# Reordering of the attention pipeline: key projection, its high/low split, last-tile turn, projection and score matmuls across PE, ACT and DVE

A Trainium2 kernel in raw Bass, reviewed for correctness before it was run.

## The reference

~~~python
import numpy as np
import jax
import jax.numpy as jnp
def _softmax(x, axis=-1):
    return jax.nn.softmax(x, axis=axis)
def _gelu(x):
    return jax.nn.gelu(x, approximate=True)
def _silu(x):
    return jax.nn.silu(x)
def _sigmoid(x):
    return jax.nn.sigmoid(x)
def _layernorm(x, axis=-1, eps=1e-05):
    m = jnp.mean(x, axis=axis, keepdims=True)
    v = jnp.var(x, axis=axis, keepdims=True)
    return (x - m) / jnp.sqrt(v + eps)
def _scatter_add(tgt, idx, src, axis=0):
    return tgt.at[idx].add(src)
def _segment_sum(src, seg, n):
    return jax.ops.segment_sum(src, seg, n)
kernel_name = 'mk_xattn_ffn_d1_seqx_r8_05dd63'
def setup_inputs(seed: int=0):
    np.random.seed(seed)
    _w = jnp.asarray
    def _rec_inputs():
        import jax
        import jax.numpy as jnp
        _rk = jax.random.key(seed)
        x = 0.002226 + 0.9996 * jax.random.normal(jax.random.fold_in(_rk, 1), (4, 256, 128), jnp.float32)
        _lenS = 256 - jax.random.randint(jax.random.fold_in(_rk, 7), (4,), 0, max(1, 256 // 4) + 1, jnp.int32)
        _lenS2 = 256 - jax.random.randint(jax.random.fold_in(_rk, 8), (4,), 0, max(1, 256 // 4) + 1, jnp.int32)
        _ctx_1024P = jax.random.normal(jax.random.fold_in(_rk, 11), (4, 16, 128), jnp.float32)
        _ctx_1024c = jax.random.dirichlet(jax.random.fold_in(_rk, 511), 0.3 * jnp.ones((16,), jnp.float32), (4, 256))
        _ctx_1024t = jnp.einsum('bsk,bkd->bsd', _ctx_1024c, _ctx_1024P)
        _ctx_1024t = _ctx_1024t * jax.lax.rsqrt(jnp.mean(jnp.square(_ctx_1024t)) + 1e-12) * 0.953939
        ctx_1024 = -0.000125008 + 0.999885 * (_ctx_1024t + 0.3 * jax.random.normal(jax.random.fold_in(_rk, 611), (4, 256, 128), jnp.float32))
        _validS = jnp.arange(256)[None, :] < _lenS[:, None]
        _validS2 = jnp.arange(256)[None, :] < _lenS2[:, None]
        _causal = jnp.tril(jnp.ones((256, 256), dtype=bool))
        mask_BxS2_bf1 = jnp.ones((4, 256), dtype=bool)
        return (x, ctx_1024, mask_BxS2_bf1)
    x, ctx_1024, mask_BxS2_bf1 = _rec_inputs()
    def _L0_xattn_setup():
        import jax, jax.numpy as jnp
        import numpy as np
        DIM = 128
        HEADS = 16
        DIM_HEAD = 64
        INNER = HEADS * DIM_HEAD
        EPS = 1e-05
        def layer_norm(x, gamma, beta):
            mu = jnp.mean(x, axis=-1, keepdims=True)
            var = jnp.var(x, axis=-1, keepdims=True)
            return (x - mu) * jax.lax.rsqrt(var + EPS) * gamma + beta
        key = jax.random.key(seed)
        ks = jax.random.split(key, 8)
        b, n, m = (8, 512, 64)
        x = jax.random.normal(ks[0], (b, n, DIM), dtype=jnp.float32)
        latents = jax.random.normal(ks[1], (b, m, DIM), dtype=jnp.float32)
        mask = jnp.ones((b, n), dtype=bool)
        s = 0.02
        Wq = jax.random.normal(ks[2], (DIM, INNER), dtype=jnp.float32) * s
        Wkv = jax.random.normal(ks[3], (DIM, 2 * INNER), dtype=jnp.float32) * s
        Wout = jax.random.normal(ks[4], (INNER, DIM), dtype=jnp.float32) * s
        g_x = jnp.ones((DIM,), jnp.float32)
        b_x = jnp.zeros((DIM,), jnp.float32)
        g_l = jnp.ones((DIM,), jnp.float32)
        b_l = jnp.zeros((DIM,), jnp.float32)
        g_o = jnp.ones((DIM,), jnp.float32)
        b_o = jnp.zeros((DIM,), jnp.float32)
        return {'x': x, 'latents': latents, 'mask': mask, 'g_x': g_x, 'b_x': b_x, 'g_l': g_l, 'b_l': b_l, 'Wq': Wq, 'Wkv': Wkv, 'Wout': Wout, 'g_o': g_o, 'b_o': b_o}
    _L0_xattn_all = _L0_xattn_setup()
    _L0_xattn_in = {k: v for k, v in _L0_xattn_all.items() if k in ('g_x', 'b_x', 'g_l', 'b_l', 'Wq', 'Wkv', 'Wout', 'g_o', 'b_o')}
    del _L0_xattn_all
    def _L0_ffn_setup():
        import jax, jax.numpy as jnp
        import numpy as np
        TOP_K = 8
        key = jax.random.key(seed)
        ks = jax.random.split(key, 6)
        B, S, D, F, E = (2, 128, 128, 64, 64)
        x = jax.random.normal(ks[0], (B, S, D), dtype=jnp.float32)
        centroids = jax.random.normal(ks[1], (E, D), dtype=jnp.float32) * 0.05
        expert_biases = jnp.zeros((E,), dtype=jnp.float32)
        Ws_up = jax.random.normal(ks[2], (D, F), dtype=jnp.float32) / np.sqrt(D)
        Ws_down = jax.random.normal(ks[3], (F, D), dtype=jnp.float32) / np.sqrt(F)
        W_up = jax.random.normal(ks[4], (E, D, F), dtype=jnp.float32) / np.sqrt(D)
        W_down = jax.random.normal(ks[5], (E, F, D), dtype=jnp.float32) / np.sqrt(F)
        return {'x': x, 'centroids': centroids, 'expert_biases': expert_biases, 'Ws_up': Ws_up, 'Ws_down': Ws_down, 'W_up': W_up, 'W_down': W_down}
    _L0_ffn_all = _L0_ffn_setup()
    _L0_ffn_in = {k: v for k, v in _L0_ffn_all.items() if k in ('centroids', 'expert_biases', 'Ws_up', 'Ws_down', 'W_up', 'W_down')}
    del _L0_ffn_all
    return {'x': x, 'ctx_1024': ctx_1024, 'mask_BxS2_bf1': mask_BxS2_bf1, 'L0_xattn_g_x': _L0_xattn_in['g_x'], 'L0_xattn_b_x': _L0_xattn_in['b_x'], 'L0_xattn_g_l': _L0_xattn_in['g_l'], 'L0_xattn_b_l': _L0_xattn_in['b_l'], 'L0_xattn_Wq': _L0_xattn_in['Wq'], 'L0_xattn_Wkv': _L0_xattn_in['Wkv'], 'L0_xattn_Wout': _L0_xattn_in['Wout'], 'L0_xattn_g_o': _L0_xattn_in['g_o'], 'L0_xattn_b_o': _L0_xattn_in['b_o'], 'L0_ffn_centroids': _L0_ffn_in['centroids'], 'L0_ffn_expert_biases': _L0_ffn_in['expert_biases'], 'L0_ffn_Ws_up': _L0_ffn_in['Ws_up'], 'L0_ffn_Ws_down': _L0_ffn_in['Ws_down'], 'L0_ffn_W_up': _L0_ffn_in['W_up'], 'L0_ffn_W_down': _L0_ffn_in['W_down']}
def reference(x, ctx_1024, mask_BxS2_bf1, L0_xattn_g_x, L0_xattn_b_x, L0_xattn_g_l, L0_xattn_b_l, L0_xattn_Wq, L0_xattn_Wkv, L0_xattn_Wout, L0_xattn_g_o, L0_xattn_b_o, L0_ffn_centroids, L0_ffn_expert_biases, L0_ffn_Ws_up, L0_ffn_Ws_down, L0_ffn_W_up, L0_ffn_W_down):
    import jax
    import jax.numpy as jnp
    def _L0_xattn_ref(x, latents, mask, g_x, b_x, g_l, b_l, Wq, Wkv, Wout, g_o, b_o):
        import jax, jax.numpy as jnp
        import numpy as np
        DIM = 128
        HEADS = 16
        DIM_HEAD = 64
        INNER = HEADS * DIM_HEAD
        EPS = 1e-05
        def layer_norm(x, gamma, beta):
            mu = jnp.mean(x, axis=-1, keepdims=True)
            var = jnp.var(x, axis=-1, keepdims=True)
            return (x - mu) * jax.lax.rsqrt(var + EPS) * gamma + beta
        scale = DIM_HEAD ** (-0.5)
        xn = layer_norm(x, g_x, b_x)
        ln = layer_norm(latents, g_l, b_l)
        b, m = (ln.shape[0], ln.shape[1])
        q = jnp.einsum('bnd,de->bne', ln, Wq)
        kv_in = jnp.concatenate([xn, ln], axis=1)
        kv = jnp.einsum('bnd,de->bne', kv_in, Wkv)
        k, v = jnp.split(kv, 2, axis=-1)
        def split_heads(t):
            return t.reshape(t.shape[0], t.shape[1], HEADS, DIM_HEAD).transpose(0, 2, 1, 3)
        q, k, v = (split_heads(q), split_heads(k), split_heads(v))
        q = q * scale
        sim = jnp.einsum('bhid,bhjd->bhij', q, k)
        full_mask = jnp.concatenate([mask, jnp.ones((b, m), dtype=bool)], axis=1)
        max_neg = -jnp.finfo(sim.dtype).max
        sim = jnp.where(full_mask[:, None, None, :], sim, max_neg)
        attn = jax.nn.softmax(sim, axis=-1)
        out = jnp.einsum('bhij,bhjd->bhid', attn, v)
        out = out.transpose(0, 2, 1, 3).reshape(b, m, INNER)
        out = jnp.einsum('bne,ed->bnd', out, Wout)
        return layer_norm(out, g_o, b_o)
    def _L0_ffn_ref(x, centroids, expert_biases, Ws_up, Ws_down, W_up, W_down):
        import jax, jax.numpy as jnp
        import numpy as np
        TOP_K = 8
        B, S, D = x.shape
        E = centroids.shape[0]
        T = B * S
        xf = x.reshape(T, D)
        shared = jax.nn.silu(xf @ Ws_up) @ Ws_down
        aff = xf @ centroids.T
        biased = aff + expert_biases
        _, idx = jax.lax.top_k(biased, TOP_K)
        sel = jnp.take_along_axis(aff, idx, axis=1)
        w = jax.nn.sigmoid(sel)
        w = w / (jnp.sum(w, axis=-1, keepdims=True) + 1e-08)
        cw = jnp.zeros((T, E), dtype=x.dtype).at[jnp.arange(T)[:, None], idx].add(w)
        h = jax.nn.silu(jnp.einsum('td,edf->etf', xf, W_up))
        y = jnp.einsum('etf,efd->etd', h, W_down)
        routed = jnp.einsum('etd,te->td', y, cw)
        return (shared + routed).reshape(B, S, D)
    x = x + _L0_xattn_ref(ctx_1024, _layernorm(x, axis=-1), mask_BxS2_bf1, L0_xattn_g_x, L0_xattn_b_x, L0_xattn_g_l, L0_xattn_b_l, L0_xattn_Wq, L0_xattn_Wkv, L0_xattn_Wout, L0_xattn_g_o, L0_xattn_b_o)
    x = x + _L0_ffn_ref(_layernorm(x, axis=-1), L0_ffn_centroids, L0_ffn_expert_biases, L0_ffn_Ws_up, L0_ffn_Ws_down, L0_ffn_W_up, L0_ffn_W_down)
    return x
_drawn_inputs = setup_inputs
def setup_inputs(seed=0):
    import zlib
    import numpy as np
    out = dict(_drawn_inputs(seed))
    spreads = {'L0_xattn_g_x': (1.0, 0.2),
     'L0_xattn_b_x': (0.0, 0.1),
     'L0_xattn_g_l': (1.0, 0.568),
     'L0_xattn_b_l': (0.0, 0.1),
     'L0_xattn_g_o': (1.0, 0.2),
     'L0_xattn_b_o': (0.0, 0.1),
     'L0_ffn_expert_biases': (0.0, 0.1)}
    factors = {}
    for name, (base, spread) in spreads.items():
        noise = np.random.default_rng([zlib.crc32(name.encode()), seed]).standard_normal(out[name].shape)
        drawn = base * np.exp(spread * noise) if base else spread * noise
        out[name] = jnp.asarray(drawn.astype(out[name].dtype))
    for name, factor in factors.items():
        out[name] = (out[name] * factor).astype(out[name].dtype)
    return out
~~~

## The kernel before

This version passed the check below.

Parts that the change does not touch are left out, as marked.

~~~python
import math
from contextlib import ExitStack
import concourse.bass as bass
from concourse import mybir
F32 = mybir.dt.float32
F32R = mybir.dt.float32r
F16 = mybir.dt.float16
U8 = mybir.dt.uint8
I32 = mybir.dt.int32
ALU = mybir.AluOpType
ACT = mybir.ActivationFunctionType
AX_X = mybir.AxisListType.X
P = 128
EPS = 1e-5
COMBINE_EPS = 1e-8
TOP_K = 8
MASKED = -1e30
LEAST = -3.0e38
RANGE16 = 4096.0
LN_RANGE16 = math.log(RANGE16)
def xattn_moe(nc, x, ctx_in, mask, g_x, b_x, g_l, b_l, wq, wkv, wout, g_o, b_o,
              centroids, expert_biases, ws_up, ws_down, w_up, w_down, out):
    B, S, D = x.shape
    T = B * S
    NT = T // P
    KEYS = 2 * S
    KT = KEYS // P
    QT = S // P
    DH = 64
    INNER = wq.shape[1]
    PAIRS = INNER // (2 * DH)
    SCALE = DH ** -0.5
    E, _, FF = w_up.shape
    FT = E * FF // P
    TILES = 2 * QT
    LEAD = 6
    assert D == P and TILES == 4 and KEYS == 512 and NT == 8 and LEAD % 2 == 0
    stack = ExitStack()
    with stack:
        def sem(name):
            return stack.enter_context(nc.semaphore(name))
# ... lines 42 to 100 left out
        over = -(-(h_end - raw_base) // (P * 4))
        assert over <= FT - LEAD and h_base + T * 4 <= v_end
        (outT,), _ = lay(h_base, [("outT", [P, T], F32)])
        (yT, y_out, last_hi, last_lo, last_wd_hi, last_wd_lo), last_end = lay(h_base, [
# ... lines 105 to 108 left out
        LAST = FT - LEAD
        UNDER = -(-(last_end - h_base) // (T * 4))
        assert UNDER + LEAD < LAST
        SCRATCH = 10
# ... lines 113 to 116 left out
        ])
        assert SCRATCH <= FT - LEAD and end3 <= raw_base
        (sel16, h_hi, h_lo, cwT16, wd_hi, wd_lo, wu_hi, wu_lo, wsu_hi, wsu_lo, xf_hi, xf_lo), end3 = lay(step_base, [
            ("sel16", [P, E, FF], F16), ("h_hi", [P, 2, T], F32R), ("h_lo", [P, 2, T], F32R),
# ... lines 121 to 126 left out
        ps = stack.enter_context(nc.psum_tensor("ps", [P, 8, 512], F32))
        OUT_BANK, K_BANK, SCORE_BANK, TURN_BANK, AV_BANK, Q_BANK = 0, 1, 2, 5, 6, 7
        SCORE_BANKS = 3
        DMA_TILES = TILES - 1
        LAST_TILE = TILES - 1
        STEPS = PAIRS * B
        U_BANK, CW_BANK, Y_BANK = 2, 6, 0
        def step(i):
            return i // (STEPS // 2), i % (STEPS // 2) // 2, 2 * (i // (STEPS // 2)) + i % 2
        def score_bank(i, t):
            return SCORE_BANK + (i * TILES + t) % SCORE_BANKS
# ... lines 138 to 141 left out
        CHUNKS = 2 * B * KT
        between = {1: ["t2"], 3: ["t3"], 9: ["k0"], 10: ["q0"], 12: ["k1"], 14: ["s0"], 15: ["b0"], 16: ["x0", "x1"], 17: ["s1"],
                   18: ["b2"], 20: ["x2"], 22: ["x3"]}
        OPENING = [item for n in range(CHUNKS) for item in [f"v{n}"] + between.get(n, [])]
        OPENING = [(item.rstrip("0123456789"), int(item.lstrip("vtkqsxb"))) for item in OPENING]
        CLOSING = LAST - 10
# ... lines 148 to 157 left out
        for what, tile, half in closing:
            if what == "spread":
                closing_low.append(("weigh", tile))
            elif what == "down" and half == 0:
                if tile + 1 < LAST:
                    closing_low.append(("low", tile + 1))
# ... lines 164 to 218 left out
        def _(sp):
# ... lines 220 to 240 left out
            def turn_p(i, t):
                sp.wait_ge(s_plo, i * DMA_TILES + t + 1)
                if t == 0 and i >= 2:
                    sp.wait_ge(s_av, i - 1)
                sp.dma_start_transpose(pT[:, i % 2, t % 2, :, t // 2, :],
                                       p16[:, t, :, :].rearrange("p a k -> p (a k)")).then_inc(s_turned[t], 16)
            def load_late():
                sp.wait_ge(s_av, STEPS // 2)
                sp.dma_start(x_res[:, :, :], x.rearrange("b (q p) d -> p (b q) d", p=P)).then_inc(s_late, 16)
                sp.dma_start(go_row[:, :], row(g_o).broadcast_to([P, P])).then_inc(s_late, 16)
# ... lines 251 to 254 left out
                sp.dma_start(wsd[:, :], ws_down).then_inc(s_late, 16)
            for i in range(STEPS):
                for t in range(DMA_TILES):
                    turn_p(i, t)
                if i == STEPS // 2 + 4:
                    load_late()
                if i % B == 2:
# ... lines 262 to 270 left out
        LATE = 16 * 7
        @block.gpsimd
        def _(pool):
# ... lines 274 to 304 left out
            def split(i, t):
# ... lines 306 to 310 left out
                pool.tensor_tensor(p16[:, t, 1, :], prob[:, t, :], p16[:, t, 0, :], ALU.subtract).then_inc(s_plo, 1)
            for i in range(STEPS):
                for t in range(DMA_TILES):
                    split(i, t)
            pool.wait_ge(s_late, LATE)
            pool.tensor_tensor(x_res[:, :, :], x_res[:, :, :],
                               bo_row[:, :].unsqueeze(1).broadcast_to([P, NT, P]), ALU.add).then_inc(s_xres, 1)
            pool.wait_ge(s_wout, STEPS)
            pool.tensor_copy(wsu_hi[:, :], wsu[:, :]).then_inc(s_sw, 1)
            pool.tensor_copy(wsd_hi[:, :], wsd[:, :]).then_inc(s_sw, 1)
# ... lines 321 to 364 left out
        def _(act):
# ... lines 366 to 386 left out
                                   scale=cols[:, 2 * part:2 * part + 1]).then_inc(s_kvT, 1)
            act.wait_ge(s_pool, 9)
            act.activation(tmp[:, 1, 0:1], ident[:, 0:1], ACT.Sqrt).then_inc(s_table, 1)
            act.wait_ge(s_wv, 16)
            act.activation(wv_hi[:, :], wkv_s[:, INNER:2 * INNER], ACT.Copy).then_inc(s_wvhi, 1)
            act.activation(squares[:, :], wkv_s[:, INNER:2 * INNER], ACT.Square,
                           accum_out=range_v[:, 0:1]).then_inc(s_squares, 1)
            root(0)
            act.wait_ge(s_wk, 16)
            act.activation(wk_hi[:, :], wkv_s[:, 0:INNER], ACT.Copy).then_inc(s_wkhi, 1)
            normalise_context(0)
            normalise_context(1)
            act.wait_ge(s_cols, 64)
            act.wait_ge(s_squares, 1)
            act.activation(squares[:, 0:4], cols[:, :], ACT.Square, accum_out=range_v[:, 1:2]).then_inc(s_squares, 1)
            evac_tokens(0)
            root(1)
            evac_tokens(1)
            normalise_context(2)
            normalise_context(3)
            act.wait_ge(s_wq, 16)
            act.activation(wq_hi[:, :], wq_s[:, :], ACT.Copy).then_inc(s_wqhi, 1)
            def exp(i, t):
                act.wait_ge(s_bias, i * 2 + t // 2 + 1)
                if i and t < DMA_TILES:
                    act.wait_ge(s_plo, (i - 1) * DMA_TILES + t + 1)
                elif i:
                    act.wait_ge(s_lastT, i)
                if i >= 2 and t == 0:
                    act.wait_ge(s_rinv, i - 1)
                act.activation(prob[:, t, :], sc[:, t, :], ACT.Exp, bias=p_bias[:, t:t + 1],
                               scale=-1.0, accum_out=p_sum[:, i % 2, t:t + 1]).then_inc(s_exp, 1)
            def shift_range(i, t):
                act.wait_ge(s_masked, i * TILES + t + 2)
                if i:
                    act.wait_ge(s_exp, (i - 1) * TILES + t + 2)
                act.activation(p_bias[:, t:t + 2], neg_max[:, t:t + 2], ACT.Identity, bias=ln_range[:, 0:1])\
                    .then_inc(s_bias, 1)
            def last_high(i):
                act.wait_ge(s_lastT, i + 1)
                if i >= 2:
                    act.wait_ge(s_av, i - 1)
                act.activation(pT[:, i % 2, LAST_TILE % 2, 0:KT, LAST_TILE // 2, :],
                               ps[:, TURN_BANK, :].rearrange("p (j c) -> p j c", j=KT), ACT.Copy).then_inc(s_lastThi, 1)
            def k_high(i):
                act.wait_ge(s_k, i + 1)
                act.activation(k_hi[:, i % 2, :], ps[:, K_BANK, :], ACT.Copy).then_inc(s_khi, 1)
            def q_high(j):
                act.wait_ge(s_q, j + 1)
                act.activation(q_hi[:, j % 2, :], ps[:, Q_BANK, :], ACT.Copy).then_inc(s_qhi, 1)
            for what, n in OPENING:
                if what == "v":
                    if n == 0:
                        act.wait_ge(s_range, 3)
                    act.wait_ge(s_v, n + 1)
                    act.activation(v16[:, n // 2, 0, n % 2 * 512:(n % 2 + 1) * 512], ps[:, v_bank(n), :], ACT.Copy,
                                   scale=range_v[:, 6:7]).then_inc(s_vhi, 1)
                elif what == "t":
                    evac_tokens(n)
                elif what == "k":
                    k_high(n)
                elif what == "q":
                    q_high(n)
                elif what == "b":
                    shift_range(0, n)
                elif what == "x":
                    exp(0, n)
            def evac_out(half):
                act.wait_ge(s_wout, STEPS // 2 * (half + 1))
                act.activation(outT[:, half * 512:(half + 1) * 512], ps[:, OUT_BANK, :], ACT.Copy)\
                    .then_inc(s_outT, 1)
            def root2(n, last):
                act.wait_ge(s_var2, last + 1)
                cut = slice(4 * n, 4 * last + 4)
                act.activation(rs[:, cut], tmp[:, 0, cut], ACT.Sqrt).then_inc(s_std2, 1)
            for i in range(1, STEPS):
                if i == STEPS // 2 + 3:
                    evac_out(0)
                if i + 1 < STEPS:
                    k_high(i + 1)
                    if i % 2 == 1:
                        q_high((i + 1) // 2)
                shift_range(i, 0)
                exp(i, 0)
                exp(i, 1)
                last_high(i - 1)
                shift_range(i, 2)
                exp(i, 2)
                exp(i, 3)
            last_high(STEPS - 1)
            act.activation(cols[:, 0:1], ident[:, 0:1], ACT.Sqrt).then_inc(s_table, 1)
            root2(0, 0)
            evac_out(1)
            root2(1, 2)
            def fill_selector(half):
                cut = slice(half * E // 2, (half + 1) * E // 2)
                act.activation(sel16[:, cut, :], pick16[:, cut].unsqueeze(2).broadcast_to([P, E // 2, FF]),
                               ACT.Copy).then_inc(s_sel, 1)
            act.wait_ge(s_pick, 3)
            fill_selector(0)
            def evac_xf(half):
                act.wait_ge(s_xhT, half + 1)
                act.activation(xfT[:, half * 512:(half + 1) * 512], ps[:, 4 + half, :], ACT.Copy)\
                    .then_inc(s_xfT, 1)
            def xf_high(half):
                act.wait_ge(s_xfT, half + 1)
                act.activation(xf_hi[:, half * 512:(half + 1) * 512], xfT[:, half * 512:(half + 1) * 512],
                               ACT.Copy).then_inc(s_xfhi, 1)
            act.wait_ge(s_shift2, 1)
            for j in range(4):
                ins = act.activation(xh[:, j, :], x1[:, j, :], ACT.Identity, bias=shift[:, j:j + 1],
                                     scale=rs[:, 4 + j:5 + j])
            ins.then_inc(s_xh, 1)
            evac_xf(0)
            xf_high(0)
            fill_selector(1)
            root2(3, 3)
            evac_xf(1)
            xf_high(1)
            act.wait_ge(s_biased, 2)
            act.activation(gate[:, :, :].rearrange("p (a j) e -> p a (j e)", a=2), ps[:, 6:8, 0:4 * E],
                           ACT.Sigmoid).then_inc(s_sigmoid, 1)
            def shared_silu():
                act.wait_ge(s_su, 1)
                act.activation(hs[:, :].rearrange("p (a c) -> p a c", a=2), ps[0:FF, Y_BANK:Y_BANK + 2, :],
                               ACT.Silu).then_inc(s_ssilu, 1)
            def shared_high():
                act.wait_ge(s_ssilu, 1)
                act.activation(h_hi[0:FF, 1, :], hs[:, :], ACT.Copy).then_inc(s_shi, 1)
            def silu(f, u):
                act.wait_ge(s_u, f + 1)
                act.activation(h_all[:, bass.ds(f * T, T)].rearrange("p (a c) -> p a c", a=2),
                               ps[:, U_BANK + 2 * u:U_BANK + 2 * u + 2, :], ACT.Silu).then_inc(s_silu, 1)
            def h_high(f, u, guard=True):
                act.wait_ge(s_h, f + 1)
                if guard:
                    act.wait_ge(s_down, f - 1)
                act.activation(h_hi[:, u, :], h_all[:, bass.ds(f * T, T)], ACT.Copy).then_inc(s_hhi, 1)
            for f in range(LEAD - 1):
                silu(f, f % 2)
                if f == 1:
                    shared_silu()
                if f == 2:
                    shared_high()
            h_high(0, 0, guard=False)
            silu(LEAD - 1, 1)
            act.wait_ge(s_sd, 1)
            h_high(1, 1, guard=False)
            silu(LEAD, 0)
            h_high(2, 0)
            silu(LEAD + 1, 1)
            with act.Fori(1, LAST // 2 - 1) as i:
                h_high(i * 2 + 1, 1)
                silu(i * 2 + LEAD, 0)
                h_high(i * 2 + 2, 0)
                silu(i * 2 + (LEAD + 1), 1)
            h_high(LAST - 1, 1)
            silu(FT - 2, 0)
            for f in range(LAST, FT):
                act.wait_ge(s_h, f + 1)
                if f == LAST:
# ... lines 548 to 554 left out
        def _(pe):
            def three(o, a_hi, a_lo, b_hi, b_lo, start=True, stop=True):
                skip = not (start and stop)
                pe.matmul(o, a_hi, b_hi, start=start, stop=False, skip_group_check=skip)
                pe.matmul(o, a_hi, b_lo, start=False, stop=False, skip_group_check=skip)
# ... lines 560 to 571 left out
            transpose_tokens(1)
            def keys(i):
                half, pair, b = step(i)
                cut = slice(pair * P, (pair + 1) * P)
                if i == 0:
                    pe.wait_ge(s_wklo, 1)
                    pe.wait_ge(s_kvlo, 2)
                if i == STEPS // 2:
                    pe.wait_ge(s_kvlo, B)
                if i:
                    pe.wait_ge(s_klo, i)
                three(ps[:, K_BANK, :], wk_hi[:, cut], wk_lo[:, cut], kv_hi[:, b, :], kv_lo[:, b, :]).then_inc(s_k, 1)
            def queries(j):
# ... lines 585 to 590 left out
                three(ps[:, Q_BANK, :].rearrange("p (b s) -> p b s", b=2), wq_hi[:, cut], wq_lo[:, cut],
                      kv_hi[:, b:b + 2, S:2 * S], kv_lo[:, b:b + 2, S:2 * S]).then_inc(s_q, 1)
            def scores(i, qt):
                at = i % 2 * S + qt * P
                taken = i * TILES + 2 * qt + 2 - SCORE_BANKS
# ... lines 596 to 608 left out
            for what, n in OPENING:
# ... lines 610 to 617 left out
                          kv_lo[:, b, j * P:(j + 1) * P], wv_hi[:, cut], wv_lo[:, cut]).then_inc(s_v, 1)
                elif what == "t":
                    transpose_tokens(n)
                elif what == "k":
                    keys(n)
                elif what == "q":
                    queries(n)
                elif what == "s":
                    if n == 0:
                        pe.wait_ge(s_klo, 1)
                        pe.wait_ge(s_qlo, 1)
                        pe.wait_ge(s_vlo, 11)
                    else:
                        pe.wait_ge(s_vlo, 12)
                    scores(0, n)
            def attend(i):
                half, pair, b = step(i)
                for t in range(DMA_TILES):
                    pe.wait_ge(s_turned[t], 16 * (i + 1))
                pe.wait_ge(s_lastTlo, i + 1)
                terms = [(j, v, p) for v, p in ((0, 0), (0, 1), (1, 0)) for j in range(KT)]
                for n, (j, v, p) in enumerate(terms):
                    for head in range(2):
                        cut = slice(head * DH, (head + 1) * DH)
                        mm = pe.matmul(ps[cut, AV_BANK, 0:S],
                                       v16[:, b * KT + j, v, pair * P + head * DH:pair * P + (head + 1) * DH],
                                       pT[:, i % 2, head, p * KT + j, :, :].rearrange("p q c -> p (q c)"),
                                       start=(n == 0), stop=(n == len(terms) - 1), skip_group_check=True)
                mm.then_inc(s_av, 1)
            def spread_inverse(i):
                pe.wait_ge(s_rinv, i + 1)
                if i:
                    pe.wait_ge(s_ao, i)
                for qt in range(QT):
                    for head in range(2):
                        t = qt * 2 + head
                        mm = pe.matmul(ps[head * DH:(head + 1) * DH, AV_BANK, S + qt * P:S + (qt + 1) * P],
                                       p_rinv[:, i % 2, t:t + 1].broadcast_to([P, DH]), ident[:, :],
                                       start=True, stop=True)
                mm.then_inc(s_rb, 1)
            def turn_last(i):
                pe.wait_ge(s_exp, (i + 1) * TILES)
                if i:
                    pe.wait_ge(s_lastTlo, i)
                for j in range(KT):
                    mm = pe.transpose(ps[:, TURN_BANK, j * P:(j + 1) * P], prob[:, LAST_TILE, j * P:(j + 1) * P],
                                      ident[:, :])
                mm.then_inc(s_lastT, 1)
            def project(i):
                pe.wait_ge(s_ao, i + 1)
                half, pair, b = step(i)
                if i == STEPS // 2:
                    pe.wait_ge(s_outT, 1)
                    clear_out()
                at = i % 2 * S
                pe.matmul(ps[:, OUT_BANK, at:at + S], wo_s[:, pair, :], ao[:, :],
                          start=False, stop=False, skip_group_check=True).then_inc(s_wout, 1)
            def clear_out():
                pe.matmul(ps[:, OUT_BANK, :], zeros16[:, 0:P], zeros16[:, :], start=True, stop=True)
            def turn_out(half, bank):
                pe.wait_ge(s_outT, half + 1)
                for j in range(4):
                    at = (4 * half + j) * P
                    mm = pe.transpose(ps[:, bank, j * P:(j + 1) * P], outT[:, at:at + P], ident[:, :])
                mm.then_inc(s_outTt, 1)
            pe.wait_ge(s_vlo, CHUNKS)
            pe.wait_ge(s_woscaled, 1)
            clear_out()
            keys(2)
            queries(1)
            for i in range(1, STEPS + 2):
                if i < STEPS:
                    pe.wait_ge(s_klo, i + 1)
                    pe.wait_ge(s_qlo, i // 2 + 1)
                    scores(i, 0)
                if i >= 3:
                    project(i - 3)
                if i >= 2:
                    spread_inverse(i - 2)
                if i < STEPS:
                    scores(i, 1)
                if i <= STEPS:
                    turn_last(i - 1)
                if i >= 2:
                    attend(i - 2)
                if i + 2 < STEPS:
                    keys(i + 2)
                    if i % 2 == 0:
                        queries(i // 2 + 1)
                if i == STEPS + 1:
                    turn_out(0, K_BANK)
            project(STEPS - 1)
            pe.wait_ge(s_late, LATE)
            pe.transpose(ps[:, AV_BANK, 0:E], cent[:, :], ident[0:E, 0:E]).then_inc(s_cent, 1)
            turn_out(1, TURN_BANK)
            def turn_input(half):
                pe.wait_ge(s_xh, half + 1)
                for j in range(4):
                    mm = pe.transpose(ps[:, 4 + half, j * P:(j + 1) * P], xh[:, 4 * half + j, :], ident[:, :])
                mm.then_inc(s_xhT, 1)
            def affinities(half):
                if half == 0:
                    pe.wait_ge(s_centT, 1)
                pe.wait_ge(s_xfT, half + 1)
                for j in range(4):
                    at = (4 * half + j) * P
                    mm = pe.matmul(ps[:, 6 + half, j * E:(j + 1) * E], xfT[:, at:at + P], centT[:, :],
                                   start=True, stop=True)
                mm.then_inc(s_aff, 1)
            def shared_up(half):
                cut = slice(half * 512, (half + 1) * 512)
                return three(ps[0:FF, Y_BANK + half, :], wsu_hi[:, :], wsu_lo[:, :],
                             xf_hi[:, cut], xf_lo[:, cut])
            def up_half(u, half, hi=wu_hi, lo=wu_lo):
                cut = slice(half * 512, (half + 1) * 512)
                return three(ps[:, U_BANK + 2 * u + half, :], hi[:, u, :], lo[:, u, :],
                             xf_hi[:, cut], xf_lo[:, cut])
            def up(f, u, hi=wu_hi, lo=wu_lo):
                pe.wait_ge(s_wu, f + 1)
                up_half(u, 0, hi, lo)
                up_half(u, 1, hi, lo).then_inc(s_u, 1)
            turn_input(0)
            affinities(0)
            pe.wait_ge(s_xflo, 1)
            pe.wait_ge(s_sw, 4)
            shared_up(0)
            turn_input(1)
            pe.wait_ge(s_wu, 2)
            up_half(0, 0)
            affinities(1)
            up_half(1, 0)
            pe.wait_ge(s_xflo, 2)
            shared_up(1).then_inc(s_su, 1)
            up_half(0, 1).then_inc(s_u, 1)
            up_half(1, 1).then_inc(s_u, 1)
            def spread(f, guard=True):
                if guard:
                    pe.wait_ge(s_h, f)
                w = sel16[:, :, :].rearrange("p e f -> p (e f)")[:, bass.ds(f * P, P)]
                for half in range(2):
                    mm = pe.matmul(ps[:, CW_BANK + half, :], w, cwT16[:, half * 512:(half + 1) * 512],
                                   start=True, stop=True)
                mm.then_inc(s_cwb, 1)
            def down_half(half, w_hi, w_lo, h_hi, h_lo):
                return three(ps[:, Y_BANK + half, :], w_hi, w_lo, h_hi, h_lo, start=False, stop=False)
            def down(f, u):
                pe.wait_ge(s_hlo, f + 1)
                pe.wait_ge(s_wd, f + 1)
                for half in range(2):
                    cut = slice(half * 512, (half + 1) * 512)
                    mm = down_half(half, wd_hi[:, u, :], wd_lo[:, u, :], h_hi[:, u, cut], h_lo[:, u, cut])
                mm.then_inc(s_down, 1)
            for f in range(2, LEAD):
                if f == LEAD - 2:
                    pe.wait_ge(s_cw, 1)
                    pe.wait_ge(s_sigmoid, 1)
                    t16 = ps[:, CW_BANK, :].bitcast(F16)
                    for j in range(NT):
                        mm = pe.transpose(t16[:, j * P:(j + 1) * P],
                                          cw16[:, j, :, :].rearrange("p a e -> p (a e)"), one16[:, :])
                    mm.then_inc(s_cwt, 1)
                if f == LEAD - 1:
# ... lines 780 to 804 left out
            for what, f, half in closing:
# ... lines 806 to 815 left out
                else:
# ... lines 817 to 822 left out
                    else:
                        mm = down_half(half, last_wd_hi[:, f - LAST, :], last_wd_lo[:, f - LAST, :],
                                       last_hi[:, f - LAST, cut], last_lo[:, f - LAST, cut])
                    if f < LAST and half == 1:
                        mm.then_inc(s_down, 1)
                    if f == FT - 1:
# ... lines 829 to 836 left out
        def _(dve):
# ... lines 838 to 942 left out
                dve.tensor_copy(rinv_sb[:, :], ps[:, AV_BANK, S:2 * S]).then_inc(s_rbsb, 1)
                dve.wait_ge(s_rbsb, i + 1)
                if i:
                    dve.wait_ge(s_wout, i)
                dve.tensor_tensor(ao[:, :], ps[:, AV_BANK, 0:S], rinv_sb[:, :], ALU.mult).then_inc(s_ao, 1)
            def last_low(i):
                dve.wait_ge(s_lastThi, i + 1)
                dve.tensor_tensor(pT[:, i % 2, LAST_TILE % 2, KT:2 * KT, LAST_TILE // 2, :],
                                  ps[:, TURN_BANK, :].rearrange("p (j c) -> p j c", j=KT),
                                  pT[:, i % 2, LAST_TILE % 2, 0:KT, LAST_TILE // 2, :], ALU.subtract)\
                   .then_inc(s_lastTlo, 1)
            def k_low(i):
                dve.wait_ge(s_khi, i + 1)
                dve.tensor_tensor(k_lo[:, i % 2, :], ps[:, K_BANK, :], k_hi[:, i % 2, :].bitcast(F32), ALU.subtract)\
                   .then_inc(s_klo, 1)
            def q_low(j):
                dve.wait_ge(s_qhi, j + 1)
                dve.tensor_tensor(q_lo[:, j % 2, :], ps[:, Q_BANK, :], q_hi[:, j % 2, :].bitcast(F32), ALU.subtract)\
                   .then_inc(s_qlo, 1)
            dve.wait_ge(s_range, 3)
            for what, n in OPENING:
                if what == "v":
                    dve.wait_ge(s_vhi, n + 1)
                    here = (slice(None), n // 2, slice(n % 2 * 512, (n % 2 + 1) * 512))
                    dve.scalar_tensor_tensor(out=v16[:, here[1], 1, here[2]], in0=ps[:, v_bank(n), :],
                                             scalar=range_v[:, 6:7], in1=v16[:, here[1], 0, here[2]],
                                             op0=ALU.mult, op1=ALU.subtract).then_inc(s_vlo, 1)
                elif what == "t":
                    split_tokens(n)
                elif what == "k":
                    k_low(n)
                elif what == "q":
                    q_low(n)
                elif what == "s":
                    if n == 0:
                        dve.wait_ge(s_mask, 16)
                        dve.tensor_scalar(mask_add[:, :, 0:S], mask_u8[:, :, :], -MASKED, MASKED, ALU.mult, ALU.add)\
                           .then_inc(s_maskadd, 1)
                        dve.wait_ge(s_maskadd, 1)
                        chained()
                    mask_scores(0, 2 * n)
                    mask_scores(0, 2 * n + 1)
            turned = [[ps[:, bank, j * P:(j + 1) * P] for j in range(4)] for bank in (K_BANK, TURN_BANK)]
            def variances(n):
                half = n // 2
                if n % 2 == 0:
                    dve.wait_ge(s_outTt, half + 1)
                    moments(turned[half], 4 * n)
                else:
                    moments([x1[:, 4 * half + j, :] for j in range(4)], 4 * n)
                dve.tensor_scalar(tmp[:, 0, 4 * n:4 * n + 4], mv[:, 4 * n:4 * n + 4, 1], EPS, None, ALU.add)\
                   .then_inc(s_var2, 1)
            def centre_and_gain(half):
                n = 2 * half
                dve.wait_ge(s_late, LATE)
                for j in range(4):
                    chain(dve.scalar_tensor_tensor(out=x1[:, 4 * half + j, :], in0=turned[half][j],
                                                   scalar=mv[:, 4 * n + j, 0:1],
                                                   in1=go_row[:, :], op0=ALU.subtract, op1=ALU.mult))
            def residual(half):
                n = 2 * half
                dve.wait_ge(s_xres, 1)
                chained()
                for j in range(4):
                    chain(dve.scalar_tensor_tensor(out=x1[:, 4 * half + j, :], in0=x1[:, 4 * half + j, :],
                                                   scalar=rs[:, 4 * n + j:4 * n + j + 1],
                                                   in1=x_res[:, 4 * half + j, :], op0=ALU.mult, op1=ALU.add))
                chained()
            def expert_input():
                inverse_std(4, (s_std2, 3), 12)
                for j in range(4):
                    ins = normalise(xh[:, 4 + j, :], x1[:, 4 + j, :], 12 + j)
                    if j < 3:
                        chain(ins)
                ins.then_inc(s_xh, 1)
            for i in range(1, STEPS):
                mask_scores(i, 0)
                mask_scores(i, 1)
                if i + 1 < STEPS:
                    k_low(i + 1)
                mask_scores(i, 2)
                mask_scores(i, 3)
                if i + 1 < STEPS and i % 2 == 1:
                    q_low((i + 1) // 2)
                invert(i - 1)
                last_low(i - 1)
                if i >= 2:
                    normalise_out(i - 2)
            invert(STEPS - 1)
            last_low(STEPS - 1)
            normalise_out(STEPS - 2)
            variances(0)
            inverse_std(4, (s_std2, 1), 0)
            centre_and_gain(0)
            normalise_out(STEPS - 1)
            residual(0)
            variances(1)
            dve.wait_ge(s_cent, 1)
            dve.tensor_copy(centT[:, :], ps[:, AV_BANK, 0:E]).then_inc(s_centT, 1)
            variances(2)
            inverse_std(8, (s_std2, 2), 4)
            dve.scalar_tensor_tensor(out=shift[:, 0:4], in0=mv[:, 4:8, 0], scalar=-1.0,
                                     in1=rs[:, 4:8], op0=ALU.mult, op1=ALU.mult).then_inc(s_shift2, 1)
            centre_and_gain(1)
            residual(1)
            variances(3)
            def take(half):
                rows = slice(4 * half, 4 * half + 4)
                if half == 1:
                    cut = slice(half * 512, (half + 1) * 512)
                    dve.wait_ge(s_xfhi, half + 1)
                    dve.tensor_tensor(xf_lo[:, cut], xfT[:, cut], xf_hi[:, cut].bitcast(F32), ALU.subtract)\
                       .then_inc(s_xflo, 1)
                dve.wait_ge(s_aff, half + 1)
                dve.tensor_tensor(biased[:, rows, :],
                                  ps[:, 6 + half, 0:4 * E].rearrange("p (j e) -> p j e", j=4),
                                  bias_row[:, :].unsqueeze(1).broadcast_to([P, 4, E]), ALU.add)\
                   .then_inc(s_biased, 1)
            def find(half):
                for j in range(4 * half, 4 * half + 4):
                    chain(dve.max(top8[:, j, :], biased[:, j, :]))
                chained()
                for j in range(4 * half, 4 * half + 4):
                    chain(dve.match_replace(left[:, j, :], top8[:, j, :], biased[:, j, :], LEAST))
            expert_input()
            take(0)
            dve.wait_ge(s_biased, 1)
            find(0)
            take(1)
            dve.wait_ge(s_biased, 2)
            find(1)
            chained()
            dve.wait_ge(s_sigmoid, 1)
            chain(dve.scalar_tensor_tensor(out=gate[:, :, :], in0=left[:, :, :], scalar=LEAST,
                                           in1=gate[:, :, :], op0=ALU.is_equal, op1=ALU.mult))
            chained()
            chain(dve.tensor_reduce(w_sum[:, 0, :], gate[:, :, :], AX_X, ALU.add))
            chained()
            chain(dve.tensor_scalar(w_sum[:, 0, :], w_sum[:, 0, :], COMBINE_EPS, 1.0 / RANGE16, ALU.add, ALU.mult))
            chained()
            chain(dve.reciprocal(w_sum[:, 1, :], w_sum[:, 0, :]))
            chained()
            chain(dve.tensor_tensor(combine[:, :, :], gate[:, :, :],
                                    w_sum[:, 1, :].unsqueeze(2).broadcast_to([P, NT, E]), ALU.mult))
            chained()
            chain(dve.tensor_copy(cw16[:, :, 0, :], combine[:, :, :]))
            chained()
            dve.tensor_tensor(cw16[:, :, 1, :], combine[:, :, :], cw16[:, :, 0, :], ALU.subtract)\
               .then_inc(s_cw, 1)
            dve.wait_ge(s_cwt, 1)
            dve.tensor_copy(cwT16[:, :], ps[:, CW_BANK, :].bitcast(F16)).then_inc(s_cwT, 1)
            def weigh(f):
                dve.wait_ge(s_silu, f + 1)
                dve.wait_ge(s_cwb, f + 1)
                hv = h_all[:, bass.ds(f * T, T)].rearrange("p (a c) -> p a c", a=2)
                dve.tensor_tensor(hv, hv, ps[:, CW_BANK:CW_BANK + 2, :], ALU.mult).then_inc(s_h, 1)
            def h_low(f, u):
                dve.wait_ge(s_hhi, f + 1)
# ... lines 1101 to 1128 left out
INPUTS = ["x", "ctx_1024", "mask_BxS2_bf1", "L0_xattn_g_x", "L0_xattn_b_x", "L0_xattn_g_l", "L0_xattn_b_l",
# ... lines 1130 to 1132 left out
def kernel(**inputs):
# ... lines 1134 to 1138 left out
    for name in INPUTS:
# ... lines 1140 to 1143 left out
        args.append(nc.dram_tensor("in_" + name, a.shape, mybir.dt.from_np(a.dtype), kind="ExternalInput").ap())
    shape = inputs["x"].shape
    args.append(nc.dram_tensor("out_0", shape, F32, kind="ExternalOutput").ap())
# ... lines 1147 to 1150 left out
~~~

## The change

The change restructures the steady-state attention loop so that the key projection for step i+2 is issued right after the first half of the scores of step i, not at the end of the trip. ACT and DVE take the matching high/low split two steps ahead: `k_high(2)` and `k_low(2)` move in front of the loops, and `k_high(i + 2)` and `k_low(i + 2)` sit inside trip i. On PE, `turn_last(i - 1)` also moves ahead of `project(i - 3)` and the second half of the scores, and `spread_inverse` sits next to `attend`. The aim is to give each engine its operands earlier and keep PE from waiting on the key split or the last-tile turn.

~~~diff
--- before.py
+++ after.py
@@ -458,18 +458,19 @@
             def root2(n, last):
                 act.wait_ge(s_var2, last + 1)
                 cut = slice(4 * n, 4 * last + 4)
                 act.activation(rs[:, cut], tmp[:, 0, cut], ACT.Sqrt).then_inc(s_std2, 1)
+            k_high(2)
             for i in range(1, STEPS):
                 if i == STEPS // 2 + 3:
                     evac_out(0)
-                if i + 1 < STEPS:
-                    k_high(i + 1)
-                    if i % 2 == 1:
-                        q_high((i + 1) // 2)
+                if i + 1 < STEPS and i % 2 == 1:
+                    q_high((i + 1) // 2)
                 shift_range(i, 0)
                 exp(i, 0)
                 exp(i, 1)
+                if i + 2 < STEPS:
+                    k_high(i + 2)
                 last_high(i - 1)
                 shift_range(i, 2)
                 exp(i, 2)
                 exp(i, 3)
@@ -689,20 +690,20 @@
                 if i < STEPS:
                     pe.wait_ge(s_klo, i + 1)
                     pe.wait_ge(s_qlo, i // 2 + 1)
                     scores(i, 0)
+                if i + 2 < STEPS:
+                    keys(i + 2)
+                if i <= STEPS:
+                    turn_last(i - 1)
                 if i >= 3:
                     project(i - 3)
+                if i < STEPS:
+                    scores(i, 1)
                 if i >= 2:
                     spread_inverse(i - 2)
-                if i < STEPS:
-                    scores(i, 1)
-                if i <= STEPS:
-                    turn_last(i - 1)
-                if i >= 2:
                     attend(i - 2)
                 if i + 2 < STEPS:
-                    keys(i + 2)
                     if i % 2 == 0:
                         queries(i // 2 + 1)
                 if i == STEPS + 1:
                     turn_out(0, K_BANK)
@@ -1014,15 +1015,16 @@
                     ins = normalise(xh[:, 4 + j, :], x1[:, 4 + j, :], 12 + j)
                     if j < 3:
                         chain(ins)
                 ins.then_inc(s_xh, 1)
+            k_low(2)
             for i in range(1, STEPS):
                 mask_scores(i, 0)
                 mask_scores(i, 1)
-                if i + 1 < STEPS:
-                    k_low(i + 1)
                 mask_scores(i, 2)
                 mask_scores(i, 3)
+                if i + 2 < STEPS:
+                    k_low(i + 2)
                 if i + 1 < STEPS and i % 2 == 1:
                     q_low((i + 1) // 2)
                 invert(i - 1)
                 last_low(i - 1)
~~~

## The check

The check is the build for the chip, then a run in the instruction-level simulator with its race detector on. The run must end, and the outputs must be finite and agree with the reference within bounds. The ways it can end:

A. it passes
B. a data race: two accesses to the same memory (SBUF, PSUM or DRAM) that nothing orders, a PSUM bank conflict among them
C. a semaphore race: a wait that different increments can meet, or an increment or clear that is not ordered with a wait and can change what the wait sees
D. deadlock or hang: instructions wait on each other for ever, whether the build finds the cycle, the simulator stops, or the run times out
E. NaN or inf turns up in an output or on the way
F. wrong values: finite, but they differ from the reference by more than the check allows
G. a read of memory that was never written or still holds another tile's data, or an access out of bounds
H. the build refuses the kernel: no space, an operand or instruction that the hardware rules do not allow, or a check of the builder such as low-precision accumulation
I. the chip stops the program with an error

## The review, before the run

Numbers: STEPS = 32, TILES = 4, DMA_TILES = 3, SCORE_BANKS = 3. Keys are double-buffered: `k_hi[:, i % 2, :]` and `k_lo[:, i % 2, :]`. Step i+2 therefore overwrites the slot that `scores(i, 0)` and `scores(i, 1)` read.

**k_hi (least trusted).** The writer is ACT in `k_high(i + 2)`, whose only own wait is `act.wait_ge(s_k, i + 1)`, so s_k >= i+3 for step i+2. The readers on PE are the score matmuls of step i.

In the old order, `keys(i + 2)` came after `scores(i, 1)` in PE's stream. The s_k increment therefore also proved that both score halves had finished with the slot. In the new order PE runs `scores(i, 0)`, `keys(i + 2)`, `turn_last(i - 1)`, `project(i - 3)`, `scores(i, 1)`. The s_k increment now fires before `scores(i, 1)` is issued.

Another chain to ACT could still close this, so each ACT wait before `k_high(i + 2)` in trip i was checked:
- `shift_range(i, 0)` waits s_masked >= 4i+2. That covers tiles 0 and 1, which come from `scores(i, 0)`, and s_exp of the previous step.
- `exp(i, 0)` and `exp(i, 1)` wait s_bias >= 2i+1, s_plo of step i-1, and s_rinv >= i-1.
- `q_high` waits on an earlier `queries`.
- `last_high(i - 1)` comes after `k_high(i + 2)`, and it would only prove `turn_last(i - 1)`, also ahead of `scores(i, 1)`.
- `shift_range(i, 2)`, the first wait that depends on `scores(i, 1)` (s_masked >= 4i+4), comes later still.

With i = 1: PE finishes `scores(1, 0)` and `keys(3)`, making s_k = 4. ACT finishes `exp(1, 1)` and may write `k_hi[:, 1, :]`. PE may meanwhile be in `turn_last(0)`, or be in the middle of `scores(1, 1)`, which reads `k_hi[:, 1, :]`. Nothing orders that write after that read. The pattern repeats each trip up to i = 29. Timing may often favour the read, but no semaphore does.

**k_lo.** `k_low(i + 2)` follows `mask_scores(i, 3)`, which needs the output of `scores(i, 1)`. Safe. This protects only the DVE write, because ACT has already written k_hi by then.

**K_BANK.** `keys(i + 2)` waits s_klo >= i+2, so `k_low(i + 1)`, and `k_high(i + 1)` before it, have read the bank. Safe. `turn_out(0, K_BANK)` follows the s_klo >= 32 wait of step 31.

**First trip.** `keys(2)` follows the opening's `scores(0, 1)`, so `k_high(2)` may reuse slot 0. `k_low(2)` gives s_klo = 3, which `keys(3)` needs. Safe.

**Counts.** k_high and k_low each still run once for steps 0 to 31: the opening does 0 and 1, the prologue does 2, and trips 1 to 29 do 3 to 31. keys matches.

**Deadlock.** `turn_last(i - 1)` needs s_exp >= 4i and s_lastTlo >= i-1, both produced by ACT and DVE trip i-1. `exp(i, 3)` needs s_lastT >= i, now available earlier. `project(16)` in PE trip 19 waits for `evac_out(0)`, which needs s_wout >= 16 from trip 18. No cycle found.

**TURN_BANK, AV_BANK, OUT_BANK.** `turn_last` keeps its s_lastTlo wait. `spread_inverse` keeps s_ao and s_rinv, and `attend` still follows it. `project` keeps s_ao. Safe.

**Score banks.** The `taken` count for `scores(i, 1)` gives 4i+1, which frees the bank of tile 0 for tile 3. Unchanged.

**q buffers.** `queries` stays after both score halves, so s_q still proves the old reads. Safe.

**Shapes, dtypes, numerics, initial contents.** No operand or formula changes. If the race hit in time, scores would mix keys of two steps, but a race detector reports the missing order first.

Chances: A 4, B 90, C 1, D 2, E 0.5, F 1.5, G 0.5, H 0.3, I 0.2.

Forecast: B.

## The result

The version failed with a data race.

~~~text
RaceCondition: Single-core race (core 0)
WRITE(k_hi_83) without proper synchronization with prior op READ(k_hi_83) which is PE instruction #159, but this WRITE is only synchronized with PE instructions through #150.
Prior Instruction I-2327 :  PE Matmult out=[dt.float32@ps_set+1024:[[4096, 128], [1, 512]]] in=[dt.float32r@k_hi_83_set+512:[[1024, 64], [1, 512]], dt.float32r@q_lo_86_set+384:[[1024, 64], [1, 128]]] start_tensor_calc=False stop_tensor_calc=True tile_size=(64, 128) tile_position=(0, 0)  update:S[s_score]++1
Current Instruction I-1211 : ACT Activation wait:S[s_k]>=4 out=[dt.float32r@k_hi_83_set+512:[[1024, 128], [1, 512]]] in=[dt.float32@ps_set+512:[[4096, 128], [1, 512]], 0, 1, 0] func=ActivationFunctionType.Copy  update:S[s_khi]++1
~~~

## The repair

A later version passed the same check. Against the failing version:

~~~diff
--- before.py
+++ after.py
@@ -453,29 +453,28 @@
                     exp(0, n)
             def evac_out(half):
                 act.wait_ge(s_wout, STEPS // 2 * (half + 1))
                 act.activation(outT[:, half * 512:(half + 1) * 512], ps[:, OUT_BANK, :], ACT.Copy)\
                     .then_inc(s_outT, 1)
             def root2(n, last):
                 act.wait_ge(s_var2, last + 1)
                 cut = slice(4 * n, 4 * last + 4)
                 act.activation(rs[:, cut], tmp[:, 0, cut], ACT.Sqrt).then_inc(s_std2, 1)
-            k_high(2)
             for i in range(1, STEPS):
                 if i == STEPS // 2 + 3:
                     evac_out(0)
                 if i + 1 < STEPS and i % 2 == 1:
                     q_high((i + 1) // 2)
                 shift_range(i, 0)
                 exp(i, 0)
                 exp(i, 1)
-                if i + 2 < STEPS:
-                    k_high(i + 2)
+                if i + 1 < STEPS:
+                    k_high(i + 1)
                 last_high(i - 1)
                 shift_range(i, 2)
                 exp(i, 2)
                 exp(i, 3)
             last_high(STEPS - 1)
             act.activation(cols[:, 0:1], ident[:, 0:1], ACT.Sqrt).then_inc(s_table, 1)
             root2(0, 0)
             evac_out(1)
             root2(1, 2)
@@ -678,27 +677,26 @@
             def turn_out(half, bank):
                 pe.wait_ge(s_outT, half + 1)
                 for j in range(4):
                     at = (4 * half + j) * P
                     mm = pe.transpose(ps[:, bank, j * P:(j + 1) * P], outT[:, at:at + P], ident[:, :])
                 mm.then_inc(s_outTt, 1)
             pe.wait_ge(s_vlo, CHUNKS)
             pe.wait_ge(s_woscaled, 1)
             clear_out()
-            keys(2)
             queries(1)
             for i in range(1, STEPS + 2):
                 if i < STEPS:
                     pe.wait_ge(s_klo, i + 1)
                     pe.wait_ge(s_qlo, i // 2 + 1)
                     scores(i, 0)
-                if i + 2 < STEPS:
-                    keys(i + 2)
+                if i + 1 < STEPS:
+                    keys(i + 1)
                 if i <= STEPS:
                     turn_last(i - 1)
                 if i >= 3:
                     project(i - 3)
                 if i < STEPS:
                     scores(i, 1)
                 if i >= 2:
                     spread_inverse(i - 2)
                     attend(i - 2)
@@ -1010,26 +1008,25 @@
                                                    in1=x_res[:, 4 * half + j, :], op0=ALU.mult, op1=ALU.add))
                 chained()
             def expert_input():
                 inverse_std(4, (s_std2, 3), 12)
                 for j in range(4):
                     ins = normalise(xh[:, 4 + j, :], x1[:, 4 + j, :], 12 + j)
                     if j < 3:
                         chain(ins)
                 ins.then_inc(s_xh, 1)
-            k_low(2)
             for i in range(1, STEPS):
                 mask_scores(i, 0)
                 mask_scores(i, 1)
                 mask_scores(i, 2)
                 mask_scores(i, 3)
-                if i + 2 < STEPS:
-                    k_low(i + 2)
+                if i + 1 < STEPS:
+                    k_low(i + 1)
                 if i + 1 < STEPS and i % 2 == 1:
                     q_low((i + 1) // 2)
                 invert(i - 1)
                 last_low(i - 1)
                 if i >= 2:
                     normalise_out(i - 2)
             invert(STEPS - 1)
             last_low(STEPS - 1)
             normalise_out(STEPS - 2)
~~~

## Which parts matter

Each of these was run through the same check:

- only the part of the repair at lines 462 to 462 (from `k_high(2)`) of the failing version: deadlocked ("DeadlockException: Deadlock detected! / simulate(): machine quiescent with 32 timeline(s) still parked — deadlock: /   core 0 I-1200: parked on SemWait { wait: SyncWait { sync_type: semaphore, id: 146, ant_name: Some("s_masked"), wait_mode: sem_ge_imm, wait_value: Some(6), wait_reg: None }, receive_overhead_ns: 4 }")
- only the part of the repair at lines 471 to 472 (from `if i + 2 < STEPS:`) of the failing version: failed with a data race ("PsumBankConflict: PSUM bank conflict (core 0): Activation READ(ps) and the earlier PE WRITE(ps) both use PSUM bank 1, partitions 0-31, and nothing orders them: the earlier instruction is PE instruction #150 and engine Activation is only synchronized with PE instructions through #147. Two engines may not access one 2048-byte PSUM bank within the same 32-partition quadrant at the same time, reads included and whether or not their bytes overlap (here partitions 0-127 on PE and 0-127 on Activation): the bank is one single-ported RAM per partition and the har")
- only the part of the repair at lines 687 to 687 (from `keys(2)`) of the failing version: deadlocked ("DeadlockException: Deadlock detected! / simulate(): machine quiescent with 34 timeline(s) still parked — deadlock: /   core 0 I-1198: parked on SemWait { wait: SyncWait { sync_type: semaphore, id: 135, ant_name: Some("s_k"), wait_mode: sem_ge_imm, wait_value: Some(3), wait_reg: None }, receive_overhead_ns: 8 }")
- only the part of the repair at lines 694 to 695 (from `if i + 2 < STEPS:`) of the failing version: failed with a data race ("PsumBankConflict: PSUM bank conflict (core 0): Activation READ(ps) and the earlier PE WRITE(ps) both use PSUM bank 1, partitions 0-31, and nothing orders them: the earlier instruction is PE instruction #150 and engine Activation is only synchronized with PE instructions through #138. Two engines may not access one 2048-byte PSUM bank within the same 32-partition quadrant at the same time, reads included and whether or not their bytes overlap (here partitions 0-127 on PE and 0-127 on Activation): the bank is one single-ported RAM per partition and the har")
- only the part of the repair at lines 1019 to 1019 (from `k_low(2)`) of the failing version: deadlocked ("DeadlockException: Deadlock detected! / simulate(): machine quiescent with 33 timeline(s) still parked — deadlock: /   core 0 I-1211: parked on SemWait { wait: SyncWait { sync_type: semaphore, id: 135, ant_name: Some("s_k"), wait_mode: sem_ge_imm, wait_value: Some(4), wait_reg: None }, receive_overhead_ns: 8 }")
- the repair without its part at lines 462 to 462 (from `k_high(2)`) of the failing version: failed with a data race ("PsumBankConflict: PSUM bank conflict (core 0): Activation READ(ps) and the earlier DVE READ(ps) both use PSUM bank 1, partitions 0-31, and nothing orders them: the earlier instruction is DVE instruction #124 and engine Activation is only synchronized with DVE instructions through #119. Two engines may not access one 2048-byte PSUM bank within the same 32-partition quadrant at the same time, reads included and whether or not their bytes overlap (here partitions 0-127 on DVE and 0-127 on Activation): the bank is one single-ported RAM per partition and the ")

## Why

**The fault.** `k_hi` has two slots, chosen by `i % 2`, so step i+2 takes the slot that step i uses. The changed PE loop issues `scores(i, 0)`, then `keys(i + 2)`, and only later `scores(i, 1)`. On ACT, `k_high(i + 2)` overwrites the slot after `act.wait_ge(s_k, i + 1)`, which for step i+2 means s_k >= i+3.

Before the change, `keys(i + 2)` came after both score halves in PE's stream. Its s_k increment therefore also proved that PE had finished reading the slot. After the change, of the two halves the same increment covers `scores(i, 0)` but not `scores(i, 1)`.

Nothing earlier in ACT's trip fills the gap. `shift_range(i, 0)` waits for s_masked >= 4i+2, which covers tiles 0 and 1. The first wait that depends on `scores(i, 1)` is `shift_range(i, 2)`, at s_masked >= 4i+4, and it comes after `k_high(i + 2)`.

**The message.** The write waits for `S[s_k]>=4`, so it is `k_high(3)`, in ACT trip i = 1. It writes `k_hi` at element 512, which is slot 1. The read uses `q_lo` at 384. Since `at = i % 2 * S + qt * P`, that is 256 + 128: an odd step with qt = 1. Its output at `ps` +1024 is bank 2, and `score_bank(1, 2)` is 2 + 6 % 3 = 2. The read is thus consistent with the head-0 matmul of `scores(1, 1)`. ACT is ordered only through PE #150, and the read is #159.

**The repair.** It shortens the lead from two steps to one on all three engines: `keys(i + 1)`, `k_high(i + 1)` and `k_low(i + 1)`. Slot (i+1) % 2 was last read by `scores(i - 1, 1)`, one trip earlier in PE's stream, so s_k >= i+2 proves that read finished. This is a real order, not a silenced check. The three prologue calls for step 2 go because trip 1 now makes that step.

**The parts.** They are one change of lead, and no part tried alone passes.
- Dropping only `k_high(2)`: ACT parks in `shift_range(1, 0)` on s_masked >= 6, ahead of its third k_high. DVE's `k_low(2)`, ahead of `mask_scores(1, 0)`, needs that third s_khi.
- Dropping only `keys(2)`: ACT's `k_high(2)` waits for s_k >= 3. The next projection, `keys(3)`, waits for s_klo >= 3, which `k_low(2)` gives only after `k_high(2)`.
- Dropping only `k_low(2)`: ACT parks in `k_high(3)` on s_k >= 4. `keys(3)` needs s_klo >= 3. DVE's third k_low now comes after `mask_scores(1, 3)`, whose scores stand behind `keys(3)` in PE's stream.
- Only the PE loop part makes `keys(2)` run twice. The second passes on s_klo >= 2 and may write bank 1 while `k_high(2)` reads it.
- Only the ACT loop part makes `k_high(2)` run twice. The second passes on s_k >= 3 while `keys(3)` may write bank 1.
- The repair without its first part also runs `k_high(2)` twice. The second read of bank 1 is not ordered with DVE's read in `k_low(2)`.

The earlier places of `turn_last(i - 1)` and of `keys` before `scores(i, 1)`, and the moved `project`, stay in the passing version. They are not faulty in themselves. The fault is `keys` before `scores(i, 1)` combined with a lead of two over two slots; `turn_last` and `project` are no part of it.

**Not settled.** The DVE part of the loop was not run alone. Keeping the lead of two and moving `k_high(i + 2)` after `shift_range(i, 2)` would put s_masked >= 4i+4 before the write; not run. The runs also do not show whether the write ever reached the slot in time to change a score.

## On a chip

It could do harm: ACT may replace `k_hi` while PE still streams it into `scores(i, 1)`, so scores would mix the keys of two steps and come out wrong. This rests on the code's missing order and on the Trainium skill's "Trainium Architecture — The Big Picture", which says engines run in parallel and that unsynchronised access to the same memory is a real hazard. Whether the timing on a chip lets it happen is not shown.

## The review in hindsight

The review was right on letter, buffer, engines and trip. The deciding step was asking what the s_k increment had proved besides the finished projection: "The s_k increment therefore also proved that both score halves had finished with the slot." It then went through the ACT waits ahead of `k_high(i + 2)` and found that `shift_range(i, 2)` comes too late.

Its example, i = 1 with s_k = 4 and `k_hi[:, 1, :]`, is the pair the tool reported. It also rightly separated `k_lo`, which `mask_scores(i, 3)` protects, from `k_hi`.

One small gap: the list "each ACT wait before `k_high(i + 2)` in trip i was checked" leaves out `evac_out(0)`, which runs in trip 19. Its wait, s_wout >= 16, is met by `project(15)` in PE trip 18, so it orders nothing about `scores(19, 1)` and the finding stands.

## What to carry to other kernels

When a producer is moved ahead of a consumer in one engine's stream, list everything its semaphore increment used to prove, including that earlier reads of a reused slot were finished. With two slots and a lead of two steps, the new step overwrites the slot of the current step, so the writer needs a wait that depends on the last read of that step. After a change of lead, check on each engine that the prologue and the loop together still make every step once: in the runs here, each part tried alone left step 2 out or made it twice on one engine, and ended in a deadlock or a PSUM bank conflict.
